# A change to a kernel

A Trainium2 kernel in raw Bass. Each change is traced through the code before it is run; then its result is given, and at the end why.

## The inputs

From the reference program:

~~~python
kernel_name = 'mk_flamingo_gated_d2_seqx_r4_b24d50'
~~~

The reference program's inputs, by name, type and shape:

~~~text
x: float32 [8, 112, 1024]
ctx_4096: float32 [8, 375, 1024]
g_xattn: float32 [2]
g_ffn: float32 [2]
L0_xattn_Wq: float32 [1024, 4096]
L0_xattn_Wk: float32 [1024, 1024]
L0_xattn_Wv: float32 [1024, 1024]
L0_xattn_Wo: float32 [4096, 1024]
L0_xattn_q_norm_w: float32 [128]
L0_xattn_k_norm_w: float32 [128]
L0_ffn_weight: float32 [1024, 1024]
L1_xattn_Wq: float32 [1536, 1024]
L1_xattn_Wk: float32 [384, 1024]
L1_xattn_Wv: float32 [384, 1024]
L1_xattn_Wo: float32 [1024, 1536]
L1_ffn_A: float32 [8, 16, 1024]
L1_ffn_B: float32 [8, 1024, 16]
L1_ffn_Wr: float32 [8, 1024]
L1_ffn_br: float32 [8]
~~~

## The kernel

This version passes the check below. Parts that the changes do not touch are left out, as marked.

~~~python
from contextlib import ExitStack
import numpy as np
import concourse.bass as bass
from concourse import mybir
F32 = mybir.dt.float32
F32R = mybir.dt.float32r
ACT = mybir.ActivationFunctionType
ALU = mybir.AluOpType
AX = mybir.AxisListType
BATCH, QLEN, HID = 8, 112, 1024
CTX = 375
KVLEN = CTX + QLEN
KVPAD = KVLEN + 1
TOKENS = BATCH * QLEN
P = 128
TT = TOKENS // P
KS = HID // P
CT = 3
CR = CTX // CT
PT = 2 * CT
ROWS = [CR] * CT + [QLEN]
KVT = len(ROWS)
BANK = 512
G = 4
def f32(ap):
    return ap.bitcast(F32)
# ... lines 27 to 39 left out
def flamingo(nc, x, ctx4096, g_xattn, g_ffn, wq0, wk0, wv0, wo0, qw0, kw0, wffn0,
# ... lines 41 to 43 left out
    def sem(name):
        in_use.append(nc.alloc_semaphore(name=name))
        return in_use[-1]
# ... lines 47 to 60 left out
    for n, L in enumerate((L0, L1)):
        scratch[L] = (dram(f"qT{n}_d", (L.kvh, L.d, G, TOKENS)),
                      (dram(f"kT{n}_d", (L.units, L.d, CTX)), dram(f"kl{n}_d", (L.kvh, L.d, TOKENS))),
                      (dram(f"v{n}_d", (BATCH * CTX, L.kvh * L.d)), dram(f"vl{n}_d", (TOKENS, L.kvh * L.d))),
                      dram(f"rT{n}_d", (BATCH, L.heads, QLEN)))
    with stack:
        ident = sb(stack, "ident", [P, P])
        gates = sb(stack, "gates", [P, 4])
        eps5 = sb(stack, "eps5", [P, 1])
        eps6 = sb(stack, "eps6", [P, 1])
# ... lines 71 to 87 stand in the diff
                    pool.memset(eps5[:], 1e-5)
                    pool.memset(eps6[:], 1e-6)
                    pool.wait_ge(zeroed, 1)
                    pool.affine_select(out=ident[:], in_=ident[:], compare_op=ALU.not_equal, fill=1.0,
                                       base=0, pattern=[[-1, P]], channel_multiplier=1).then_inc(diag, 1)
                    pool.wait_ge(diag, 1)
                @block.scalar
                def _(act):
                    act.wait_ge(loaded, 80)
                    act.activation(gates[:], gates[:], ACT.Tanh).then_inc(gated, 1)
                @block.vector
# ... lines 99 to 120 stand in the diff
                    def _(dve):
# ... lines 122 to 129 stand in the diff
                                dve.bn_aggr(mv[:, t, :], stats[:, t, :, :]).then_inc(s_mv, 1)
                            if 1 <= step <= TT:
                                dve.wait_ge(s_sd, step)
                                dve.reciprocal(rstd[:, step - 1:step], rstd[:, step - 1:step]).then_inc(s_rstd, 1)
                                dve.wait_ge(s_rstd, step)
                                dve.scalar_tensor_tensor(out=shift[:, step - 1:step], in0=mv[:, step - 1, 0:1], scalar=-1.0,
                                                         in1=rstd[:, step - 1:step], op0=ALU.mult, op1=ALU.mult).then_inc(s_shift, 1)
                            if tops is not None:
                                w, w_loaded, x_tops, w_tops, topped = tops
                                if 2 <= step < TT + 2:
                                    dve.wait_ge(s_xn, step - 1)
                                    dve.tensor_reduce(x_tops[:, step - 2:step - 1], xn[:, step - 2, :], AX.X, ALU.max,
# ... lines 142 to 147 left out
                            if xt is None and step >= 3:
                                for q in range(KS // G):
                                    t, n = step - 3, 2 * (step - 3) + q
                                    dve.wait_ge(hi_done, n + 1)
                                    dve.tensor_tensor(xt_lo[:, G * q:G * q + G, t * P:(t + 1) * P], banks[n % 4][:],
                                                      f32(xt_hi[:, G * q:G * q + G, t * P:(t + 1) * P]), ALU.subtract).then_inc(lo_done, 1)
                    @block.tensor
                    def _(pe):
                        for n in range(2 * TT):
                            t, q = n // 2, n % 2
                            pe.wait_ge(s_xn, t + 1)
                            if n >= 4:
                                pe.wait_ge(lo_done if xt is None else hi_done, n - 3)
                            for j in range(G):
                                last = pe.transpose(banks[n % 4][:, j, :],
                                                    xn[:, t, (G * q + j) * P:(G * q + j + 1) * P], ident[:])
# ... lines 164 to 181 left out
        class Weights:
            def __init__(self, tag, st, L, fetch, turned_first, bufs=1):
# ... lines 184 to 187 left out
                self.loaded = [sem(f"{tag}_w_loaded{b}") for b in range(bufs)]
# ... lines 189 to 192 left out
            def ahead(self, c):
                return self.raw[:, self.buffer(c)], self.fetch(c), self.loaded[self.buffer(c)]
            def buffer(self, c):
                return c % self.bufs if self.bufs > 1 else 0
            def load(self, sp, c):
                b = self.buffer(c)
                sp.dma_start(self.raw[:, b], self.fetch(c)).then_inc(self.loaded[b], 16)
            def wait_loaded(self, eng, c):
                eng.wait_ge(self.loaded[self.buffer(c)], 16 * (c // self.bufs if self.bufs > 1 else c) + 16)
# ... lines 202 to 220 left out
            def cut_lo(self, eng, b, c, k):
                eng.wait_ge(self.hi_done, KS * c + k + 1)
                eng.tensor_tensor(self.lo[:, b, k, :], self.slab(c, k), f32(self.hi[:, b, k, :]),
                                  ALU.subtract).then_inc(self.lo_dve if self.on_dve(k) else self.lo_pool, 1)
# ... lines 225 to 240 left out
        def latents(tag, L, xt_hi, xt_lo, W, ahead):
            CW, D = L.cw, L.d
# ... lines 243 to 246 left out
            with ExitStack() as st:
# ... lines 248 to 287 left out
                with nc.Block() as block:
                    @block.sync
                    def _(sp):
                        W.wait(sp, 1)
                        W.load(sp, 1)
                        def pair(i, kinds, more, before):
                            if not more:
                                for dst, src, arrived in ahead:
                                    sp.dma_start(dst, src).then_inc(arrived, 16)
# ... lines 297 to 357 left out
                    def _(act):
                        def put(i, kinds, n):
# ... lines 360 to 367 left out
                            act.activation(stage[0:D, p, :, :], qt[p][0:D, :, :], ACT.Copy, scale=scale[kind]).then_inc(staged[p], 1)
                        def pair(i, kinds, more, before):
                            for n in range(PAIR):
# ... lines 371 to 373 left out
                                if L.normed and kinds[c][0] != "V":
# ... lines 375 to 377 left out
                                    act.activation(inv[:, p, :], inv[:, p, :], ACT.Sqrt, scale=1.0 / D, bias=eps6[:]).then_inc(rooted, 1)
# ... lines 379 to 399 left out
                    def _(dve):
                        def pair(i, kinds, more, before):
                            for n in range(PAIR):
                                c, t, p = n // TT, n % TT, n % 2
                                m = PAIR * i + n
                                if L.normed and kinds[c][0] != "V":
# ... lines 406 to 411 left out
                                    dve.tensor_tensor(qn[:, p, :].rearrange("p (g d) -> p g d", g=G),
                                                      y[p][:, 0:CW].rearrange("p (g d) -> p g d", g=G),
                                                      inv[:, p, :].unsqueeze(2).broadcast_to([P, G, D]), ALU.mult).then_inc(normed[p], 1)
# ... lines 415 to 426 left out
        def context(tag, L, W, xin, x_loaded, source):
            CW, D, NK, T, R = L.cw, L.d, L.nkc, PT, CR
# ... lines 429 to 431 left out
            with ExitStack() as st:
                w_hi = sb(st, f"{tag}_whi", [P, C, KS, CW], F32R)
                w_lo = sb(st, f"{tag}_wlo", [P, C, KS, CW], F32R)
                xt_hi = sb(st, f"{tag}_xthi", [P, 2, KS, P], F32R)
                xt_lo = sb(st, f"{tag}_xtlo", [P, 2, KS, P], F32R)
# ... lines 437 to 466 left out
                with nc.Block() as block:
                    @block.sync
                    def _(sp):
# ... lines 470 to 472 left out
                        def step(i, j, left):
                            n = i * T + j
                            if left == 2:
                                sp.wait_ge(x_turned, 2 * n + 2)
                                sp.dma_start(xin[0:R, j % 2, :], source(i, j + 2)).then_inc(x_loaded[j % 2], 16)
# ... lines 478 to 483 left out
                        for c in range(C):
                            sp.wait_ge(stored[c], 16 * (BATCH // 2) * T + 1)
# ... lines 486 to 494 left out
                    def _(pe):
# ... lines 496 to 501 left out
                        def step(i, j, left):
                            n, p = i * T + j, j % 2
                            for what in order:
# ... lines 505 to 514 left out
                                elif what[0] == "X" and left:
                                    pe.wait_ge(x_loaded[1 - p], 16 * (i * (T // 2) + (j + 1) // 2 + 1))
# ... lines 517 to 525 left out
                        pe.wait_ge(x_loaded[0], 16)
# ... lines 527 to 536 left out
                    def _(act):
                        def x_highs(n, p):
                            for q in range(2):
                                act.wait_ge(x_turned, 2 * n + q + 1)
                                act.activation(xt_hi[:, p, G * q:G * q + G, 0:R], xb[q][:, :, 0:R], ACT.Copy).then_inc(x_hi_done, 1)
# ... lines 542 to 550 left out
                        def step(i, j, left):
                            n = i * T + j
                            for what in order:
                                c = int(what[1])
                                if what[0] == "Y":
# ... lines 556 to 559 left out
                                    elif L.normed:
# ... lines 561 to 563 left out
                                        act.activation(inv[0:R, c, :], inv[0:R, c, :], ACT.Sqrt, scale=1.0 / D, bias=eps6[0:R, :]).then_inc(rooted, 1)
# ... lines 565 to 569 left out
                                elif what[0] == "K":
                                    act.wait_ge(turned[c], n + 2)
                                    act.wait_ge(stored[c], 16 * n + 1)
                                    act.activation(staging(c), tb[c][0:D, :, 0:R], ACT.Copy,
                                                   scale=kw[0:D, :] if L.normed else 1.0).then_inc(staged[c], 1)
                        walk(act, step)
                    @block.vector
                    def _(dve):
                        def x_lows(n, p):
                            for q in range(2):
                                dve.wait_ge(x_hi_done, 2 * n + q + 1)
                                dve.tensor_tensor(xt_lo[:, p, G * q:G * q + G, 0:R], xb[q][:, :, 0:R],
                                                  f32(xt_hi[:, p, G * q:G * q + G, 0:R]), ALU.subtract).then_inc(x_lo_done, 1)
# ... lines 583 to 591 left out
                        def step(i, j, left):
                            n = i * T + j
                            for what in order:
                                c = int(what[1])
                                if what[0] == "Y" and c < NK and L.normed:
# ... lines 597 to 603 left out
                                    dve.tensor_tensor(yn[0:R, c, :].rearrange("p (g d) -> p g d", g=G),
                                                      y[c][0:R, 0:CW].rearrange("p (g d) -> p g d", g=G),
                                                      inv[0:R, c, :].unsqueeze(2).broadcast_to([R, G, D]), ALU.mult).then_inc(normed[c], 1)
# ... lines 607 to 609 left out
        def attention(tag, L, oT, rinv):
            D, U = L.d, L.units
            qT_d, (kT_d, kl_d), (v_d, vl_d), _ = scratch[L]
            GP = L.kvh // 2
            with ExitStack() as st:
                qr = sb(st, f"{tag}_qr", [D, 2, G * QLEN])
                kr = sb(st, f"{tag}_kr", [D, 2, KVPAD])
                vr = sb(st, f"{tag}_vr", [P, 2, KVT, D])
                qs = sb(st, f"{tag}_q", [D, 2, 2, G * QLEN], F32R)
                ks = sb(st, f"{tag}_k", [D, 2, 2, KVPAD], F32R)
                vs = sb(st, f"{tag}_v", [P, 2, 2, KVT, D], F32R)
                pr = sb(st, f"{tag}_p", [QLEN, 2, G, KVPAD])
                nmax = sb(st, f"{tag}_nmax", [QLEN, 2, G])
                rsum = sb(st, f"{tag}_rsum", [QLEN, 2, G])
                pt_hi = sb(st, f"{tag}_pthi", [P, KVT, G * QLEN], F32R)
                pt_lo = sb(st, f"{tag}_ptlo", [P, KVT, G * QLEN], F32R)
                s = [ps(st, f"{tag}_s{h}", [QLEN, BANK]) for h in range(G)]
                tb = [ps(st, f"{tag}_tb{b}", [P, G * QLEN]) for b in range(2)]
                o = [ps(st, f"{tag}_o{p}", [P, G * QLEN]) for p in range(2)]
                padded = sem(f"{tag}_padded")
# ... lines 630 to 636 stand in the diff
                qk_used = [sem(f"{tag}_qku{p}") for p in range(2)]
                exped = [sem(f"{tag}_exped{h}") for h in range(G)]
                maxed, inverted = sem(f"{tag}_maxed"), sem(f"{tag}_inverted")
                turned = [sem(f"{tag}_turned{x}") for x in range(KVT)]
                hi_done, lo_done = sem(f"{tag}_hi_s"), sem(f"{tag}_lo_s")
# ... lines 642 to 655 left out
                with nc.Block() as block:
                    @block.sync
                    def _(sp):
                        sp.wait_ge(padded, 2)
                        with sp.Fori(0, BATCH) as b:
                            with sp.Fori(0, GP) as gp:
                                for p in range(2):
# ... lines 663 to 665 left out
                                    sp.dma_start(qr[:, p, :].rearrange("d (g s) -> d g s", g=G),
                                                 qT_d[gp * 2 + p, :, :, bass.ds(b * QLEN, QLEN)]).then_inc(qk_loaded[p], 16)
                                    sp.dma_start(kr[:, p, 0:CTX], kT_d[u, :, :]).then_inc(qk_loaded[p], 16)
                                    sp.dma_start(kr[:, p, CTX:KVLEN], kl_d[gp * 2 + p, :, bass.ds(b * QLEN, QLEN)]).then_inc(qk_loaded[p], 16)
                                    sp.wait_ge(v_cut[p], half + 1)
                                    cols = bass.ds((gp * 2 + p) * D, D)
                                    sp.dma_start(vr[0:CR, p, 0:CT, :], v_d[bass.ds(b * CTX, CTX), cols].rearrange("(j r) d -> r j d", r=CR)).then_inc(v_loaded[p], 16)
                                    sp.dma_start(vr[0:QLEN, p, CT, :], vl_d[bass.ds(b * QLEN, QLEN), cols]).then_inc(v_loaded[p], 16)
                    @block.gpsimd
                    def _(pool):
                        pool.memset(kr[:, :, KVLEN:KVPAD], 0.0).then_inc(padded, 1)
                        pool.memset(vr[:, :, CT, :], 0.0).then_inc(padded, 1)
                        for p in range(2):
# ... lines 679 to 686 stand in the diff
                            pool.wait_ge(v_used[p], half + 1)
                            pool.wait_ge(v_loaded[p], 32 * half + 32)
                            pool.sem_inc(arrived, 1)
                            pool.tensor_copy(vs[0:CR, p, 0, :, :], vr[0:CR, p, :, :]).then_inc(v_hi, 1)
                            pool.wait_ge(v_hi, 2 * half + p + 1)
                            pool.tensor_tensor(vs[0:CR, p, 1, :, :], vr[0:CR, p, :, :], f32(vs[0:CR, p, 0, :, :]), ALU.subtract).then_inc(v_cut[p], 1)
                        def step(i, p, more, first=False):
# ... lines 694 to 702 left out
                    def _(pe):
                        def scores(p, h, half, u):
                            if h == 0:
                                pe.wait_ge(qk_cut[p], half + 2)
                            if not (isinstance(u, int) and u == 0):
                                pe.wait_ge(exped[h], u)
                            last = product(pe, s[h][:, 0:KVPAD], qs[:, p, 0, h * QLEN:(h + 1) * QLEN], qs[:, p, 1, h * QLEN:(h + 1) * QLEN],
                                           ks[:, p, 0, :], ks[:, p, 1, :], True, True)
                            last.then_inc(scored[h] if h < G - 1 else qk_used[p], 1)
                        def multiply(p, x, i, u):
# ... lines 713 to 717 left out
                            last = product(pe, o[p][0:D, :], vs[0:r, p, 0, x, :], vs[0:r, p, 1, x, :],
                                           pt_hi[0:r, x, :], pt_lo[0:r, x, :], x == 0, x == KVT - 1)
                            last.then_inc(multiplied[x] if x < KVT - 1 else v_used[p], 1)
                        def step(i, p, more, first=False):
                            u = 2 * i + p
                            for what in ORDER:
# ... lines 724 to 726 left out
                                elif what[0] == "T":
                                    if x == 0:
                                        pe.wait_ge(exped[G - 1], u + 1)
                                    if not first or x >= 2:
                                        pe.wait_ge(lo_done, KVT * u + x - 1)
                                    r = ROWS[x]
                                    for h in range(G):
                                        last = pe.transpose(tb[x % 2][0:r, h * QLEN:(h + 1) * QLEN], pr[:, p, h, x * CR:x * CR + r], ident[0:QLEN, 0:QLEN])
                                    last.then_inc(turned[x], 1)
                                elif what[0] == "V":
                                    multiply(p, x, i, u)
                                elif what[0] == "v" and not first:
                                    multiply(1 - p, x, i + p - 1, u - 1)
                        for one in qk_used + v_used + multiplied + turned:
                            pe.sem_inc(one, 1)
                        for h in range(G):
                            scores(0, h, 0, 0)
                        walk(pe, step)
                        for x in (2, 3):
                            multiply(1, x, U // 2 - 1, U - 1)
                    @block.scalar
                    def _(act):
# ... lines 749 to 758 left out
                        def step(i, p, more, first=False):
                            u = 2 * i + p
                            for what in ACT_ORDER:
# ... lines 762 to 773 left out
                                elif what == "o" and p == 1:
                                    act.wait_ge(v_used[0], i + 2)
                                    act.activation(oT[:, bass.ds(u - 1, 1), :], o[0][0:D, :].unsqueeze(1), ACT.Copy).then_inc(o_read[0], 1)
# ... lines 777 to 783 left out
                    def _(dve):
# ... lines 785 to 790 left out
                        def invert(p, u):
                            dve.wait_ge(exped[G - 1], u + 1)
                            dve.reciprocal(rinv[:, bass.ds(u, 1), :], rsum[:, p:p + 1, :]).then_inc(inverted, 1)
                        def cut_k(p, half):
                            dve.wait_ge(qk_used[p], half + 1)
                            dve.wait_ge(qk_loaded[p], 48 * half + 48)
                            dve.tensor_copy(ks[:, p, 0, :], kr[:, p, :]).then_inc(k_hi[p], 1)
                        def keep_sums(i, u):
                            dve.wait_ge(v_used[1], i + 2)
                            dve.tensor_copy(oT[:, bass.ds(u, 1), :], o[1][0:D, :].unsqueeze(1)).then_inc(o_read[1], 1)
                        def step(i, p, more, first=False):
                            u = 2 * i + p
                            for what in DVE_ORDER:
# ... lines 804 to 806 left out
                                elif what[0] == "T":
                                    dve.wait_ge(hi_done, KVT * u + x + 1)
                                    dve.tensor_tensor(pt_lo[0:ROWS[x], x, :], tb[x % 2][0:ROWS[x], :], f32(pt_hi[0:ROWS[x], x, :]),
                                                      ALU.subtract).then_inc(lo_done, 1)
                                    if x == 0:
                                        invert(p, u)
                                elif what == "k" and more == 2:
                                    cut_k(p, i + 1)
                                elif what == "o" and p == 0 and not first:
# ... lines 816 to 821 stand in the diff
                        walk(dve, step)
                        keep_sums(U // 2 - 1, U - 1)
        def out_project(tag, L, oT, rinv, wo, x_sb, gate, source=None):
            D, H = L.d, L.heads
            flip = not L.normed
            rT_d = scratch[L][3]
            NR = L.units * G // P
            NM = BANK // P
            o_v = oT[:].rearrange("d (b g) (h s) -> d b g h s", b=BATCH, h=G)
            with ExitStack() as st:
                rt = sb(st, f"{tag}_rt", [P, NR, QLEN])
                rb = sb(st, f"{tag}_rb", [D, 2, BATCH, QLEN])
                raw = sb(st, f"{tag}_raw", [P, 2, NM, D] if flip else [D, 2, BANK])
                w_hi = sb(st, f"{tag}_whi", [D, 2, BANK], F32R)
                w_lo = sb(st, f"{tag}_wlo", [D, 2, BANK], F32R)
                o_hi = sb(st, f"{tag}_ohi", [D, 2, TOKENS], F32R)
                o_lo = sb(st, f"{tag}_olo", [D, 2, TOKENS], F32R)
                y = [ps(st, f"{tag}_y{t}", [P, BANK]) for t in range(TT)]
                tb = ps(st, f"{tag}_tb", [P, BANK])
                x_loaded, r_turned, r_copied, r_stored = (sem(f"{tag}_{n}") for n in ("xl", "rturned", "rcopied", "rstored"))
                raw_loaded, r_loaded, o_normed, wt_done, wh_done, wl_done, oh_done, ol_done, used = (
                    [sem(f"{tag}_{n}{p}") for p in range(2)] for n in ("rawl", "rl", "on", "wt", "wh", "wl", "oh", "ol", "used"))
                y_ready, y_read = sem(f"{tag}_yready"), sem(f"{tag}_yread")
                def walk(eng, step):
                    for half in range(2):
                        def group(g, first, last):
                            for h in range(G):
                                step(half, g, h, half * (H // 2) + g * 2 + h // 2, first and h == 0, last and h == G - 1)
                        group(0, True, False)
                        if L.kvh > 2:
                            with eng.Fori(1, L.kvh - 1) as g:
                                group(g, False, False)
                        group(L.kvh - 1, False, True)
# ... lines 855 to 875 stand in the diff
                    @block.gpsimd
                    def _(pool):
                        def step(half, g, h, m, first, last):
                            p = h % 2
# ... lines 880 to 886 stand in the diff
                        walk(pool, step)
                    @block.scalar
                    def _(act):
                        act.wait_ge(r_turned, NR)
                        for n in range(NR):
                            act.activation(rt[:, n, :], tb[:, n * P:n * P + QLEN], ACT.Copy).then_inc(r_copied, 1)
                        def step(half, g, h, m, first, last):
                            p = h % 2
                            act.wait_ge(used[p], m)
                            if flip:
                                act.wait_ge(wt_done[p], m + 1)
                                act.activation(w_hi[:, p, :], tb[0:D, :], ACT.Copy).then_inc(wh_done[p], 1)
# ... lines 899 to 901 left out
                            if half == 0:
                                act.wait_ge(o_normed[p], m + 1)
                            act.activation(o_hi[:, p, :].rearrange("d (b s) -> d b s", b=BATCH), o_v[:, :, g, h, :], ACT.Copy).then_inc(oh_done[p], 1)
                        walk(act, step)
                    @block.tensor
                    def _(pe):
                        for n in range(NR):
                            pe.transpose(tb[:, n * P:n * P + QLEN], rinv[:].rearrange("q u h -> q (u h)")[:, n * P:(n + 1) * P],
                                         ident[0:QLEN, 0:QLEN]).then_inc(r_turned, 1)
                        pe.wait_ge(r_copied, NR)
                        def turn(p, m):
                            pe.wait_ge(raw_loaded[p], 16 * m + 16)
                            for n in range(NM):
                                last = pe.transpose(tb[0:D, n * P:(n + 1) * P], raw[:, p, n, :], ident[:])
# ... lines 916 to 918 left out
                        def step(half, g, h, m, first, last):
# ... lines 920 to 924 left out
                            for t in range(TT):
                                if first and half:
                                    pe.wait_ge(y_read, t + 1)
                                mm = product(pe, y[t][:], o_hi[:, p, t * P:(t + 1) * P], o_lo[:, p, t * P:(t + 1) * P],
                                             w_hi[:, p, :], w_lo[:, p, :], first, last)
# ... lines 930 to 934 left out
                    def _(dve):
                        def step(half, g, h, m, first, last):
                            p = h % 2
                            if half == 0:
                                dve.wait_ge(r_loaded[p], 16 * m + 16)
                                dve.tensor_tensor(o_v[:, :, g, h, :], o_v[:, :, g, h, :], rb[:, p, :, :], ALU.mult).then_inc(o_normed[p], 1)
# ... lines 941 to 947 stand in the diff
                            if last:
                                if source is not None:
                                    dve.wait_ge(x_loaded, 16)
                                for t in range(TT):
# ... lines 952 to 955 left out
                                    cols = x_sb[:, t, half * BANK:(half + 1) * BANK]
# ... lines 957 to 959 left out
        def scaled_ffn(x_sb):
# ... lines 961 to 963 left out
            with ExitStack() as st:
                xt = sb(st, "f0_xt", [P, KS, TOKENS])
# ... lines 966 to 970 left out
                loaded = [sem(f"f0_loaded{k}") for k in range(KS)]
                topped = sem("f0_topped")
                with ExitStack() as st2:
                    xn = sb(st2, "f0_xn", [P, TT, HID])
                    layer_norm("f0_ln", x_sb, xn, preload=[(w[:, k, :], wffn0[k * P:(k + 1) * P, :], loaded[k]) for k in range(KS)],
                               xt=xt, tops=(w, loaded, x_tops, w_tops, topped))
                xt_hi = sb(st, "f0_xthi", [P, KS, TOKENS], F32R)
                xt_lo = sb(st, "f0_xtlo", [P, KS, TOKENS], F32R)
# ... lines 979 to 986 left out
                with nc.Block() as block:
                    @block.gpsimd
                    def _(pool):
                        pool.wait_ge(maxed, 2)
                        pool.partition_all_reduce(most[:], most[:], P, bass.bass_isa.ReduceOp.max).then_inc(reduced, 1)
                        for j in range(SLABS):
                            pool.wait_ge(w_hi_s, j + 1)
                            pool.tensor_tensor(w_lo[:, j % KS, :], w_slab(j), f32(w_hi[:, j % KS, :]), ALU.subtract).then_inc(w_lo_s, 1)
                    @block.scalar
                    def _(act):
                        act.wait_ge(chain, 3)
                        for j in range(SLABS + 1):
                            if j < KS:
                                act.activation(xt[:, j, :], xt[:, j, :], ACT.Copy, scale=scl[:, 0:1]).then_inc(x_scaled, 1)
                            if j < SLABS:
                                act.activation(w_slab(j), w_slab(j), ACT.Copy, scale=scl[:, 1:2]).then_inc(w_scaled, 1)
                            if 1 <= j <= KS:
                                act.wait_ge(x_clipped, j)
                                act.activation(xt_hi[:, j - 1, :], xt[:, j - 1, :], ACT.Copy).then_inc(x_hi_s, 1)
# ... lines 1006 to 1011 left out
                    def _(dve):
# ... lines 1013 to 1027 left out
                        for j in range(SLABS):
                            if j < KS:
                                dve.wait_ge(x_scaled, j + 1)
                                dve.tensor_scalar(xt[:, j, :], xt[:, j, :], LIMIT, -LIMIT, ALU.min, ALU.max).then_inc(x_clipped, 1)
                            dve.wait_ge(w_scaled, j + 1)
                            dve.tensor_scalar(w_slab(j), w_slab(j), LIMIT, -LIMIT, ALU.min, ALU.max).then_inc(w_clipped, 1)
                            if j < KS:
                                dve.wait_ge(x_hi_s, j + 1)
                                dve.tensor_tensor(xt_lo[:, j, :], xt[:, j, :], f32(xt_hi[:, j, :]), ALU.subtract).then_inc(x_lo_s, 1)
# ... lines 1037 to 1062 left out
        def routed_lora(x_sb):
# ... lines 1064 to 1067 left out
            with ExitStack() as st:
                xt_hi = sb(st, "f1_xthi", [P, KS, TOKENS], F32R)
                xt_lo = sb(st, "f1_xtlo", [P, KS, TOKENS], F32R)
# ... lines 1071 to 1073 left out
                loaded = sem("f1_loaded")
                with ExitStack() as st2:
                    xn = sb(st2, "f1_xn", [P, TT, HID])
# ... lines 1077 to 1093 left out
                rb = [ps(st, f"f1_rb{n}", [P, BANK]) for n in range(2)]
# ... lines 1095 to 1103 left out
                with nc.Block() as block:
                    @block.sync
                    def _(sp):
                        for t in range(TT):
                            sp.wait_ge(added, 2 * t + 2)
                            sp.dma_start(out_rows[t * P:(t + 1) * P, :], x_sb[:, t, :]).then_inc(stored, 16)
                        sp.wait_ge(stored, 16 * TT)
                    @block.tensor
                    def _(pe):
# ... lines 1113 to 1117 left out
                        pe.wait_ge(loaded, 16 * (2 + EX))
# ... lines 1119 to 1124 left out
                        for g, (tiles, tokens) in enumerate(GROUPS):
                            up(bank(rb[g], g)[0:EX], slice(0, EX), tokens).then_inc(r_ready, 1)
# ... lines 1127 to 1130 left out
                        for g, (tiles, tokens) in enumerate(GROUPS):
                            up(bank(ab[g], g), slice(EX, NW), tokens).then_inc(a_ready, 1)
                            if g == 0:
                                pe.wait_ge(r_copied, 2)
# ... lines 1135 to 1155 left out
                    def _(act):
# ... lines 1157 to 1159 left out
                        for g, (tiles, tokens) in enumerate(GROUPS):
                            act.wait_ge(r_ready, g + 1)
                            act.activation(logit_t[:, tokens], bank(rb[g], g)[0:EX], ACT.Copy).then_inc(r_copied, 1)
# ... lines 1163 to 1174 left out
                    def _(dve):
                        for k in range(KS):
                            dve.wait_ge(whi, k + 1)
                            dve.tensor_tensor(wra_lo[:, k, :], yo[k % 4][:, 0:NW], f32(wra_hi[:, k, :]), ALU.subtract).then_inc(wlo, 1)
                        for c in range(2):
                            dve.wait_ge(whi, KS + c + 1)
                            dve.tensor_tensor(wb_lo[:, c * BANK:(c + 1) * BANK], yo[c][:], f32(wb_hi[:, c * BANK:(c + 1) * BANK]),
                                              ALU.subtract).then_inc(wlo, 1)
                        shape = [P, TT, EX]
                        dve.wait_ge(l_turned, 1)
                        dve.tensor_tensor(logit[:], rb[0][:, 0:TT * EX].rearrange("p (t e) -> p t e", e=EX),
                                          brb[:].unsqueeze(1).broadcast_to(shape), ALU.add).then_inc(chain, 1)
# ... lines 1187 to 1189 left out
                        dve.tensor_tensor(logit[:], logit[:], nmax[:].unsqueeze(2).broadcast_to(shape), ALU.add).then_inc(chain, 1)
# ... lines 1191 to 1197 left out
                        dve.tensor_tensor(score[:], score[:], tot[:].unsqueeze(2).broadcast_to(shape), ALU.mult).then_inc(chain, 1)
                        dve.wait_ge(chain, 7)
                        dve.tensor_copy(spread[:].rearrange("p t (e r) -> p (t e) r", e=EX),
                                        score[:].rearrange("p t e -> p (t e)").unsqueeze(2).broadcast_to([P, TT * EX, RANK])).then_inc(spread_s, 1)
# ... lines 1202 to 1205 left out
                        for g, (tiles, tokens) in enumerate(GROUPS):
                            dve.wait_ge(low_hi_s, g + 1)
                            dve.tensor_tensor(low_lo[:, tokens], low[:, tokens], f32(low_hi[:, tokens]), ALU.subtract).then_inc(low_lo_s, 1)
                        for n in range(2 * TT):
                            t, c = n // 2, n % 2
                            dve.wait_ge(o_ready, n + 1)
                            cols = x_sb[:, t, c * BANK:(c + 1) * BANK]
                            dve.scalar_tensor_tensor(out=cols, in0=yo[n % 4][:], scalar=gates[:, 3:4], in1=cols,
                                                     op0=ALU.mult, op1=ALU.add).then_inc(added, 1)
        def attend(n, L, x_sb, wo, source=None):
            with ExitStack() as st:
                oT = sb(st, f"oT{n}", [L.d, L.units, G * QLEN])
                rinv = sb(st, f"rinv{n}", [QLEN, L.units, G])
                attention(f"at{n}", L, oT, rinv)
                next_stage()
                out_project(f"o{n}", L, oT, rinv, wo, x_sb, n, source=source)
                next_stage()
        def project(n, L, wq, wk, wv, x_sb=None, source=None):
            flip = not L.normed
            of_q, of_k, of_v = (chunk_of(w, L, flip) for w in (wq, wk, wv))
            def latents_chunk(c):
                if isinstance(c, int) and c >= L.kvh:
# ... lines 1228 to 1231 left out
            def rows(i, j):
                return ctx_rows[bass.ds(i * (PT * CR) + j * CR, CR), :]
            with ExitStack() as st:
                Wc = Weights(f"kv{n}", st, L, context_chunk, flip, bufs=2)
                xin = sb(st, f"kv{n}_xin", [P, 2, HID])
                x_loaded = [sem(f"kv{n}_xl{p}") for p in range(2)]
                with ExitStack() as st1:
                    Wl = Weights(f"q{n}", st1, L, latents_chunk, flip)
                    xt_hi = sb(st1, f"xthi{n}", [P, KS, TOKENS], F32R)
                    xt_lo = sb(st1, f"xtlo{n}", [P, KS, TOKENS], F32R)
# ... lines 1242 to 1253 stand in the diff
        scaled_ffn(x_sb)
        next_stage()
        project(1, L1, wq1, wk1, wv1, x_sb=x_sb)
        attend(1, L1, x_sb, wo1)
        routed_lora(x_sb)
# ... lines 1259 to 1261 left out
def kernel(**inputs):
# ... lines 1263 to 1272 left out
    args.append(nc.dram_tensor("out_0_dram", (BATCH, QLEN, HID), _mybir.dt.float32, kind="ExternalOutput").ap())
# ... lines 1274 to 1276 left out
~~~

## The check

Each version is built for the chip and then run in the instruction-level simulator with its race detector on. The run must end, and the outputs must be finite and agree with the reference within bounds. A version can fail by a data race, a semaphore race, a deadlock, NaN or inf, wrong values, a read of memory that it has not written, or a refusal by the build. The simulator fills memory that was never written with NaN and refuses most reads of bytes that still belong to an earlier tile.

## Change 1, to the kernel above

~~~diff
--- before.py
+++ after.py
@@ -71,17 +71,20 @@
         qw = sb(stack, "qw", [P, 1])
         kw = sb(stack, "kw", [P, 1])
         brb = sb(stack, "brb", [P, 8])
-        def constants():
+        def constants(ahead):
             loaded, zeroed, diag, gated = sem("c_loaded"), sem("c_zeroed"), sem("c_diag"), sem("c_gated")
             with nc.Block() as block:
                 @block.sync
                 def _(sp):
+                    for dst, src, arrived in ahead[:1]:
+                        sp.dma_start(dst, src).then_inc(arrived, 16)
                     sp.dma_start(gates[:, 0:2], g_xattn.rearrange("(a n) -> a n", a=1).broadcast_to([P, 2])).then_inc(loaded, 16)
                     sp.dma_start(gates[:, 2:4], g_ffn.rearrange("(a n) -> a n", a=1).broadcast_to([P, 2])).then_inc(loaded, 16)
                     sp.dma_start(qw[:], qw0.rearrange("(n a) -> n a", a=1)).then_inc(loaded, 16)
                     sp.dma_start(kw[:], kw0.rearrange("(n a) -> n a", a=1)).then_inc(loaded, 16)
                     sp.dma_start(brb[:], br1.rearrange("(a n) -> a n", a=1).broadcast_to([P, 8])).then_inc(loaded, 16)
-                    sp.wait_ge(loaded, 80)
+                    for dst, src, arrived in ahead[1:]:
+                        sp.dma_start(dst, src).then_inc(arrived, 16)
                 @block.gpsimd
                 def _(pool):
                     pool.memset(ident[:], 0.0).then_inc(zeroed, 1)
@@ -99,22 +102,18 @@
                 def _(dve):
                     dve.wait_ge(loaded, 80)
                     dve.tensor_scalar(qw[:], qw[:], L0.scale, None, ALU.mult).then_inc(gated, 1)
-        def layer_norm(tag, x_sb, xn, xt_hi=None, xt_lo=None, source=None, preload=(), xt=None, tops=None):
+        def layer_norm(tag, x_sb, xn, xt_hi=None, xt_lo=None, x_loaded=None, preload=(), xt=None, tops=None):
             with ExitStack() as st:
                 stats = sb(st, f"{tag}_stats", [P, TT, 2, 6])
                 mv = sb(st, f"{tag}_mv", [P, TT, 2])
                 rstd = sb(st, f"{tag}_rstd", [P, TT])
                 shift = sb(st, f"{tag}_shift", [P, TT])
                 banks = [ps(st, f"{tag}_ps{i}", [P, G, P]) for i in range(4)]
-                loaded = [sem(f"{tag}_loaded{t}") for t in range(TT)]
                 s_stats, s_mv, s_sd, s_rstd, s_shift, s_xn, turned, hi_done, lo_done = (
                     sem(f"{tag}_{n}") for n in ("stats_s", "mv_s", "sd_s", "rstd_s", "shift_s", "xn_s", "turned", "hi_s", "lo_s"))
                 with nc.Block() as block:
                     @block.sync
                     def _(sp):
-                        if source is not None:
-                            for t in range(TT):
-                                sp.dma_start(x_sb[:, t, :], source[t * P:(t + 1) * P, :]).then_inc(loaded[t], 16)
                         for dst, src, arrived in preload:
                             sp.dma_start(dst, src).then_inc(arrived, 16)
                     @block.vector
@@ -122,8 +121,8 @@
                         for step in range(TT + 3):
                             if step < TT:
                                 t = step
-                                if source is not None:
-                                    dve.wait_ge(loaded[t], 16)
+                                if x_loaded is not None:
+                                    dve.wait_ge(x_loaded[t], 16)
                                 for h in range(2):
                                     dve.bn_stats(stats[:, t, h, :], x_sb[:, t, h * BANK:(h + 1) * BANK]).then_inc(s_stats, 1)
                                 dve.wait_ge(s_stats, 2 * t + 2)
@@ -630,7 +629,7 @@
                 qk_loaded = [sem(f"{tag}_qkl{p}") for p in range(2)]
                 v_loaded = [sem(f"{tag}_vl{p}") for p in range(2)]
                 k_hi, q_hi = ([sem(f"{tag}_{n}hi{p}") for p in range(2)] for n in "kq")
-                v_hi, arrived = sem(f"{tag}_vhi"), sem(f"{tag}_arrived")
+                v_hi, arrived, k_first = sem(f"{tag}_vhi"), sem(f"{tag}_arrived"), sem(f"{tag}_kfirst")
                 qk_cut = [sem(f"{tag}_qkc{p}") for p in range(2)]
                 v_cut = [sem(f"{tag}_vc{p}") for p in range(2)]
                 scored = [sem(f"{tag}_scored{h}") for h in range(G - 1)]
@@ -679,8 +678,11 @@
                             pool.sem_inc(qk_cut[p], 1)
                             pool.sem_inc(v_cut[p], 1)
                         def cut_qk(p, half):
-                            pool.wait_ge(k_hi[p], half + 1)
-                            pool.tensor_tensor(ks[:, p, 1, :], kr[:, p, :], f32(ks[:, p, 0, :]), ALU.subtract)
+                            if not (isinstance(half, int) and half == 0 and p == 0):
+                                pool.wait_ge(k_hi[p], half + 1)
+                                pool.tensor_tensor(ks[:, p, 1, :], kr[:, p, :], f32(ks[:, p, 0, :]), ALU.subtract)
+                            else:
+                                pool.wait_ge(k_first, 1)
                             pool.wait_ge(q_hi[p], half + 1)
                             pool.tensor_tensor(qs[:, p, 1, :], qr[:, p, :], f32(qs[:, p, 0, :]), ALU.subtract).then_inc(qk_cut[p], 1)
                         def cut_v(p, half):
@@ -816,6 +818,8 @@
                                     keep_sums(i - 1, u - 1)
                         dve.sem_inc(o_read[1], 1)
                         cut_k(0, 0)
+                        dve.wait_ge(k_hi[0], 1)
+                        dve.tensor_tensor(ks[:, 0, 1, :], kr[:, 0, :], f32(ks[:, 0, 0, :]), ALU.subtract).then_inc(k_first, 1)
                         cut_k(1, 0)
                         for h in range(G):
                             neg_max(0, h, 0, 0)
@@ -855,21 +859,22 @@
                 with nc.Block() as block:
                     @block.sync
                     def _(sp):
-                        sp.wait_ge(r_copied, NR)
-                        sp.dma_start(rT_d.rearrange("b h s -> (b h) s").rearrange("(n p) s -> p n s", p=P), rt[:]).then_inc(r_stored, 16)
-                        sp.wait_ge(r_stored, 16)
                         def step(half, g, h, m, first, last):
                             p = h % 2
-                            if half == 0:
-                                sp.wait_ge(o_normed[p], m)
-                                sp.dma_start(rb[:, p, :, :], rT_d[:, bass.ds(g * G + h, 1), :].rearrange("b o s -> o b s")
-                                             .broadcast_to([D, BATCH, QLEN])).then_inc(r_loaded[p], 16)
                             sp.wait_ge(wl_done[p], m)
                             if flip:
                                 src = wo[half * BANK:(half + 1) * BANK, bass.ds((g * G + h) * D, D)].rearrange("(m p) d -> p m d", p=P)
                                 sp.dma_start(raw[:, p, :, :], src).then_inc(raw_loaded[p], 16)
                             else:
                                 sp.dma_start(raw[:, p, :], wo[bass.ds((g * G + h) * D, D), half * BANK:(half + 1) * BANK]).then_inc(raw_loaded[p], 16)
+                            if half == 0:
+                                if first:
+                                    sp.wait_ge(r_copied, NR)
+                                    sp.dma_start(rT_d.rearrange("b h s -> (b h) s").rearrange("(n p) s -> p n s", p=P), rt[:]).then_inc(r_stored, 16)
+                                    sp.wait_ge(r_stored, 16)
+                                sp.wait_ge(o_normed[p], m)
+                                sp.dma_start(rb[:, p, :, :], rT_d[:, bass.ds(g * G + h, 1), :].rearrange("b o s -> o b s")
+                                             .broadcast_to([D, BATCH, QLEN])).then_inc(r_loaded[p], 16)
                             if source is not None and half == 0 and isinstance(g, int) and g == 0 and h == G - 1:
                                 sp.dma_start(x_sb[:], source.rearrange("(t p) n -> p t n", p=P)).then_inc(x_loaded, 16)
                         walk(sp, step)
@@ -880,7 +885,7 @@
                             if not flip:
                                 pool.wait_ge(wh_done[p], m + 1)
                                 pool.tensor_tensor(w_lo[:, p, :], raw[:, p, :], f32(w_hi[:, p, :]), ALU.subtract).then_inc(wl_done[p], 1)
-                            if half == 0:
+                            if half == 0 and not first:
                                 pool.wait_ge(oh_done[p], m + 1)
                                 pool.tensor_tensor(o_lo[:, p, :].rearrange("d (b s) -> d b s", b=BATCH), o_v[:, :, g, h, :],
                                                    f32(o_hi[:, p, :]).rearrange("d (b s) -> d b s", b=BATCH), ALU.subtract).then_inc(ol_done[p], 1)
@@ -941,7 +946,7 @@
                             if flip:
                                 dve.wait_ge(wh_done[p], m + 1)
                                 dve.tensor_tensor(w_lo[:, p, :], tb[0:D, :], f32(w_hi[:, p, :]), ALU.subtract).then_inc(wl_done[p], 1)
-                            if half:
+                            if half or first:
                                 dve.wait_ge(oh_done[p], m + 1)
                                 dve.tensor_tensor(o_lo[:, p, :].rearrange("d (b s) -> d b s", b=BATCH), o_v[:, :, g, h, :],
                                                   f32(o_hi[:, p, :]).rearrange("d (b s) -> d b s", b=BATCH), ALU.subtract).then_inc(ol_done[p], 1)
@@ -1242,12 +1247,16 @@
                     with ExitStack() as st2:
                         x_in = x_sb if x_sb is not None else sb(st2, f"x_rows{n}", [P, TT, HID])
                         xn = sb(st2, f"xn{n}", [P, TT, HID])
-                        layer_norm(f"a{n}_ln", x_in, xn, xt_hi, xt_lo, source=source, preload=[Wl.ahead(0)])
+                        if source is None:
+                            layer_norm(f"a{n}_ln", x_in, xn, xt_hi, xt_lo, preload=[Wl.ahead(0)])
+                        else:
+                            rows_loaded = [sem(f"x_loaded{t}") for t in range(TT)]
+                            constants([(x_in[:, t, :], source[t * P:(t + 1) * P, :], rows_loaded[t]) for t in range(TT)] + [Wl.ahead(0)])
+                            layer_norm(f"a{n}_ln", x_in, xn, xt_hi, xt_lo, x_loaded=rows_loaded)
                     latents(f"q{n}", L, xt_hi, xt_lo, Wl,
                             [(xin[0:CR, j, :], rows(0, j), x_loaded[j]) for j in range(2)] + [Wc.ahead(0), Wc.ahead(1)])
                 context(f"kv{n}", L, Wc, xin, x_loaded, rows)
                 next_stage()
-        constants()
         project(0, L0, wq0, wk0, wv0, source=x_rows)
         x_sb = sb(stack, "x_sb", [P, TT, HID])
         attend(0, L0, x_sb, wo0, source=x_rows)
~~~

### Trace

1. Diff, in order.
- `constants(ahead)`: `ahead[:1]` is loaded in front of the five constant loads and the rest behind them. The sync wait `loaded` >= 80 goes.
- `layer_norm`: loses its own `loaded` semaphores and its source loads. Vector waits on `x_loaded[t]` instead.
- `attention`: new semaphore `k_first`. Pool's `cut_qk(0, 0)` skips the k subtraction, and Vector writes `ks[:, 0, 1, :]`.
- `out_project` sync: the `raw` load now precedes the `rT_d` store and the `rb` load.
- `out_project` Pool and Vector: the first `o_lo` moves from Pool to Vector.
- `project`: creates `rows_loaded` and calls `constants`. The top-level `constants()` call goes.

2. Constants, removed wait. Can a block end with a constant load unseen? `loaded` gets 5 x 16 = 80. Scalar still has `act.wait_ge(loaded, 80)` and Vector has `dve.wait_ge(loaded, 80)`, and 80 needs every increment of all five. So `gates`, `qw`, `kw` and `brb` have landed before those two engines leave the block. The row loads use other semaphores and cannot fill `loaded`. Both waits remain, so the removed one carried nothing alone.

3. Row loads. TT = 896 / 128 = 7. The list has seven rows plus `Wl.ahead(0)`: `ahead[:1]` is row 0, and `ahead[1:]` is rows 1 to 6 plus the weights. Each `rows_loaded[t]` gets one load of 16, and Vector waits for 16 before `bn_stats` of tile t, for t = 0, 3 and 6 alike. `x_in` and `Wl.raw` are allocated before the call, and neither is written by another engine in the constants block. Scalar's read of `x_in` comes after the `s_shift` chain, as far as the printed increments show; its own lines are left out, but the chain starts behind the same Vector wait as before.

4. Is `Wl.ahead(0)` issued exactly once? For source given, the second call passes no `preload`, so it is issued once from constants, 16 on `Wl.loaded[0]`. For `source is None` it goes through `preload`, once. `latents` then starts with `W.wait(sp, 1)` and `W.load(sp, 1)`, with unchanged counts. In layer 0 the sync body of `layer_norm` is now an empty loop; it issues nothing, and nothing in the block waits on it.

5. Are constants ready at first use? `ident` is finished by `affine_select` in the constants block, and `eps5` by a Pool memset there. Both are read only in later blocks, and that call still precedes the `layer_norm` block. `gates` and `brb` are read much later. Layer 1 has `source=None`, so constants run once. The name `x_loaded{t}` differs from `kv{n}_xl{p}`. Seven semaphores replace the seven that `layer_norm` lost.

6. Attention, Vector side. `cut_k(0, 0)` waits `qk_used[0]` >= 1 (given by the `pe.sem_inc`) and `qk_loaded[0]` >= 48 (three loads), then copies the high part and raises `k_hi[0]` to 1. The new lines wait `k_hi[0]` >= 1. The Trainium skill warns that the drain does not make a same-engine read-after-write safe, and this semaphore wait covers it. The pad column of `kr` was memset by Pool before `padded` reached 2; sync waits for that before loading, so `qk_loaded` orders it for Vector. Operands are SBUF, all starting at partition 0, in the shapes Pool used.

7. Attention, Pool side. Is `ks[:, 0, 1, :]` ordered before Tensor's read? Pool waits `k_first` >= 1, then writes the q low part and raises `qk_cut[0]` to 2 (1 from the opening `sem_inc`). Tensor waits `half + 2` = 2. The chain is Vector, `k_first`, Pool, `qk_cut`, Tensor. Also, a reload of `kr[:, 0]` behind `qk_cut` comes after both Vector reads; the exact sync wait is left out, but `qk_cut` now implies strictly the same reads as before.

8. The next trip, half 1, p 0: Pool waits `k_hi[0]` >= 2 and writes the same low slot. `k_hi[0]` = 2 comes from `cut_k(0, 1)`, after `qk_used[0]` >= 2, after Tensor's product. The new Vector instruction adds nothing to `k_hi`, so counts hold. p = 1 fails the `p == 0` test and keeps its old path. A register half fails `isinstance`. The calls of `cut_qk` are left out; a call with literal (0, 0) matches the single Vector one. Vector waits for nothing from Pool here beyond the load chain, so no cycle forms.

9. Out_project sync, first step: m = 0, `wl_done[0]` >= 0 passes and `raw[0]` is loaded. Then `r_copied` >= NR, the `rT_d` store, `r_stored` >= 16, `o_normed[0]` >= 0, and the `rb` load. `first` is true for h = 0 of group 0 in each half; `half == 0` admits only one. So the DRAM store has landed before any `rb` read. `raw` is a buffer of its own, touched by nothing in the transpose of `rinv`. In the flipped case Tensor's turn into `tb` still follows `pe.wait_ge(r_copied, NR)`.

10. Does the new order lock up? At step 2 (h = 2, p = 0, m = 1) sync waits `wl_done[0]` >= 1 before loading `rb`. Not flipped: Pool's `w_lo` needs `wh_done[0]`, which needs `raw` 0, already issued. Flipped: Vector's step 0 needs `rb` 0, issued in step 0, and `wh_done[0]`, from Tensor's turn of `raw` 0. In a middle trip, step s needs only products of step s-2, whose `raw` and `rb` were both issued earlier. The WAR on `rb` keeps `o_normed[p]` >= m, and the WAR on `raw` keeps `wl_done[p]` >= m. In half 1 no `rb` is loaded, as before.

11. First `o_lo`. Pool's test is `half == 0 and not first`, Vector's is `half or first`: exact complements, since `first` in half 1 is Vector's already. Vector waits `oh_done[0]` >= 1, and Scalar raises that after `o_normed[0]` >= 1, which Vector gave earlier in the same step. Before that wait Vector also does the flipped `w_lo`, so Tensor's next turn is not held by it. No deadlock; this also orders the in-place product before its second read.

12. Can Pool's increment stand in for Vector's on `ol_done[0]`? Pool's m = 1 waits `oh_done[0]` >= 2. Scalar gives that after `act.wait_ge(used[0], 1)`, raised by Tensor after the step 0 product, which consumed `ol_done[0]` = 1. Tensor's wait lines are left out, but half 1 unflipped already splits `w_lo` on Pool and `o_lo` on Vector, the very split of the new first step, so the printed design must wait on both semaphores. The same `used` chain orders the two writers of `o_lo[:, 0]`.

13. Weighing. No fault met. Sizes do not grow beyond one semaphore. The riskiest new access is Vector's write of `ks[:, 0, 1, :]` read by Tensor, closed by `pool.wait_ge(k_first, 1)` in front of the increment of `qk_cut`; next is the mixed `ol_done[0]`, closed by `act.wait_ge(used[p], m)`. The remaining doubt lies in left-out waits. The forecast is a pass.

Verdict before the run: it passes the check (chance of passing: 91 in 100).

### Result

The version passed the check.

## Why change 1 passed

A near version failed with a data race:

~~~text
RaceCondition: Single-core race (core 0)
WRITE(at0_kr) without proper synchronization with prior op READ(at0_kr) which is DVE instruction #518, but this WRITE is only synchronized with DVE instructions through #516. The current op is SDMA packets on HWDGE queue of SP (qSPDynamicHW) engines 0,1,2,3,4,5,6,7,8,9,10,11,12,13,14,15 (#243 on engine 0).
Prior Instruction I-8287 : DVE TensorTensor wait:S[at0_khi0]>=1 out=[dt.float32r@at0_k_set+488:[[1952, 128], [1, 488]]] in=[dt.float32@at0_kr_set:[[976, 128], [1, 488]], dt.float32@at0_k_set:[[1952, 128], [1, 488]]] op=AluOpType.subtract  update:S[at0_kfirst]++1
[cut]
~~~

From that version to this one:

~~~diff
--- before.py
+++ after.py
@@ -682,4 +682,6 @@
                                 pool.wait_ge(k_hi[p], half + 1)
                                 pool.tensor_tensor(ks[:, p, 1, :], kr[:, p, :], f32(ks[:, p, 0, :]), ALU.subtract)
+                            else:
+                                pool.wait_ge(k_first, 1)
                             pool.wait_ge(q_hi[p], half + 1)
                             pool.tensor_tensor(qs[:, p, 1, :], qr[:, p, :], f32(qs[:, p, 0, :]), ALU.subtract).then_inc(qk_cut[p], 1)
@@ -740,5 +742,4 @@
                         for one in qk_used + v_used + multiplied + turned:
                             pe.sem_inc(one, 1)
-                        pe.wait_ge(k_first, 1)
                         for h in range(G):
                             scores(0, h, 0, 0)
~~~

The most fragile point is the first k subtraction, moved from Pool to Vector. It reads `kr[:, 0, :]`, which the sync queue later refills. Previously Pool read `kr` in the instruction before the q subtraction that raises `qk_cut`; Vector's read needs its own link to that increment. Here it is `pool.wait_ge(k_first, 1)`, placed before the q subtraction. `qk_cut[0]` reaches 2 only after Vector has read `kr` and written the low half of `ks`, so one increment covers the refill and Tensor's `pe.wait_ge(qk_cut[p], half + 2)`.

The near version had no such Pool wait; it had `pe.wait_ge(k_first, 1)` before `scores(0, h, 0, 0)`. That guarded Tensor's read of `ks`, but gave the refill no link to `k_first`. The message names exactly this pair: the SP queue's WRITE of `at0_kr` against the READ by DVE instruction #518 (I-8287, which updates `at0_kfirst`), with the write ordered only through #516. The refill's own wait is left out; it is likely on `qk_cut`. The deciding rule, from the message: a DMA overwrite must be ordered after every earlier read of the buffer. Waiting on another reader's semaphore does that for the reads of other engines only if that reader is itself ordered after them, as Pool now is by its wait.

The trace in hindsight. The forecast was right. Step 7 decided it: it follows Vector, `k_first`, Pool, `qk_cut`, Tensor, and adds that "a reload of `kr[:, 0]` behind `qk_cut` comes after both Vector reads", the pair the near version raced on. Step 7 rests on the left-out sync wait, which the near version's message supports. Step 12 infers Tensor's waits on both semaphores ("must wait on both semaphores") from the half 1 split, and step 3 leans on left-out Scalar lines. The pass settles these two doubts for the simulator; a chip is not run.

To carry over. When the first-trip read of a DMA-filled buffer moves to another engine, check that its completion reaches the increment that permits the refill, as well as the consumer of its result.
